# Layer-1 routing: draining the per-tile slot-index partial sums from PSUM while attention and expert fillers share the same banks

A Trainium2 kernel in Tile, reviewed for correctness before it was run.

## The reference

~~~python
import numpy as np
import jax
import jax.numpy as jnp
def _softmax(x, axis=-1):
    return jax.nn.softmax(x, axis=axis)
def _gelu(x):
    return jax.nn.gelu(x, approximate=True)
def _silu(x):
    return jax.nn.silu(x)
def _sigmoid(x):
    return jax.nn.sigmoid(x)
def _layernorm(x, axis=-1, eps=1e-05):
    m = jnp.mean(x, axis=axis, keepdims=True)
    v = jnp.var(x, axis=axis, keepdims=True)
    return (x - m) / jnp.sqrt(v + eps)
def _scatter_add(tgt, idx, src, axis=0):
    return tgt.at[idx].add(src)
def _segment_sum(src, seg, n):
    return jax.ops.segment_sum(src, seg, n)
kernel_name = 'mk_prb_d2_jaxref_r8_2739e7'
def setup_inputs(seed: int=0):
    np.random.seed(seed)
    _w = jnp.asarray
    def _L0_attn_setup():
        import jax, jax.numpy as jnp
        import numpy as np
        B, S, H = (4, 256, 256)
        key = jax.random.key(seed)
        k1, k2, k3 = jax.random.split(key, 3)
        xav_qkv = float(np.sqrt(6.0 / (H + 3 * H)))
        xav_out = float(np.sqrt(6.0 / (H + H)))
        return {'hidden_states': jax.random.normal(k1, (B, S, H), dtype=jnp.float32), 'w_qkv': jax.random.uniform(k2, (3 * H, H), minval=-xav_qkv, maxval=xav_qkv, dtype=jnp.float32), 'b_qkv': jnp.zeros((3 * H,), dtype=jnp.float32), 'w_out': jax.random.uniform(k3, (H, H), minval=-xav_out, maxval=xav_out, dtype=jnp.float32), 'b_out': jnp.zeros((H,), dtype=jnp.float32)}
    _L0_attn_in = _L0_attn_setup()
    def _L0_ffn_setup():
        import jax, jax.numpy as jnp
        import numpy as np
        TOP_K = 4
        key = jax.random.key(seed)
        ks = jax.random.split(key, 8)
        B, S, H, E, F = (1, 256, 256, 16, 176)
        Fs = 2 * F
        s = 0.02
        return {'hidden_states': jax.random.normal(ks[0], (B, S, H), jnp.float32), 'gate_weight': jax.random.normal(ks[1], (E, H), jnp.float32) * s, 'w_gate': jax.random.normal(ks[2], (E, H, F), jnp.float32) * s, 'w_up': jax.random.normal(ks[3], (E, H, F), jnp.float32) * s, 'w_down': jax.random.normal(ks[4], (E, F, H), jnp.float32) * s, 'ws_gate': jax.random.normal(ks[5], (H, Fs), jnp.float32) * s, 'ws_up': jax.random.normal(ks[6], (H, Fs), jnp.float32) * s, 'ws_down': jax.random.normal(ks[7], (Fs, H), jnp.float32) * s}
    _L0_ffn_in = _L0_ffn_setup()
    def _L1_attn_setup():
        import math
        import jax, jax.numpy as jnp
        import numpy as np
        MODEL_DIM = 256
        N_HEADS = 32
        N_GROUPS = 8
        R = N_HEADS // N_GROUPS
        HEAD_DIM = MODEL_DIM // N_HEADS
        KV_DIM = MODEL_DIM // R
        B, S = (1, 256)
        key = jax.random.key(seed)
        k1, k2, k3 = jax.random.split(key, 3)
        scale = 0.02
        return {'x': jax.random.normal(k1, (B, S, MODEL_DIM), dtype=jnp.float32), 'w_qkv': jax.random.normal(k2, (MODEL_DIM + 2 * KV_DIM, MODEL_DIM), dtype=jnp.float32) * scale, 'b_qkv': jnp.zeros((MODEL_DIM + 2 * KV_DIM,), dtype=jnp.float32), 'w_out': jax.random.normal(k3, (MODEL_DIM, MODEL_DIM), dtype=jnp.float32) * scale, 'b_out': jnp.zeros((MODEL_DIM,), dtype=jnp.float32)}
    _L1_attn_in = _L1_attn_setup()
    def _L1_ffn_setup():
        import jax, jax.numpy as jnp
        import numpy as np
        NUM_ROUTED = 7
        TOP_K = 3
        D = 256
        H = 256
        B, S = (4, 256)
        def _expert_ffn(x, w1, wg, w2):
            return jax.nn.silu(x @ w1) * (x @ wg) @ w2
        key = jax.random.key(seed)
        ks = jax.random.split(key, 8)
        s = 0.02
        return {'x': jax.random.normal(ks[0], (B, S, D), jnp.float32), 'W1': jax.random.normal(ks[1], (NUM_ROUTED, D, H), jnp.float32) * s, 'Wg': jax.random.normal(ks[2], (NUM_ROUTED, D, H), jnp.float32) * s, 'W2': jax.random.normal(ks[3], (NUM_ROUTED, H, D), jnp.float32) * s, 'Ws1': jax.random.normal(ks[4], (D, H), jnp.float32) * s, 'Wsg': jax.random.normal(ks[5], (D, H), jnp.float32) * s, 'Ws2': jax.random.normal(ks[6], (H, D), jnp.float32) * s, 'gate_w': jax.random.normal(ks[7], (D, NUM_ROUTED), jnp.float32) * s, 'gate_b': jnp.zeros((NUM_ROUTED,), jnp.float32), 'biases': jnp.zeros((NUM_ROUTED,), jnp.float32)}
    _L1_ffn_in = _L1_ffn_setup()
    _d = {'L0_attn_hidden_states': _L0_attn_in['hidden_states'], 'L0_attn_w_qkv': _L0_attn_in['w_qkv'], 'L0_attn_b_qkv': _L0_attn_in['b_qkv'], 'L0_attn_w_out': _L0_attn_in['w_out'], 'L0_attn_b_out': _L0_attn_in['b_out'], 'L0_ffn_gate_weight': _L0_ffn_in['gate_weight'], 'L0_ffn_w_gate': _L0_ffn_in['w_gate'], 'L0_ffn_w_up': _L0_ffn_in['w_up'], 'L0_ffn_w_down': _L0_ffn_in['w_down'], 'L0_ffn_ws_gate': _L0_ffn_in['ws_gate'], 'L0_ffn_ws_up': _L0_ffn_in['ws_up'], 'L0_ffn_ws_down': _L0_ffn_in['ws_down'], 'L1_attn_w_qkv': _L1_attn_in['w_qkv'], 'L1_attn_b_qkv': _L1_attn_in['b_qkv'], 'L1_attn_w_out': _L1_attn_in['w_out'], 'L1_attn_b_out': _L1_attn_in['b_out'], 'L1_ffn_W1': _L1_ffn_in['W1'], 'L1_ffn_Wg': _L1_ffn_in['Wg'], 'L1_ffn_W2': _L1_ffn_in['W2'], 'L1_ffn_Ws1': _L1_ffn_in['Ws1'], 'L1_ffn_Wsg': _L1_ffn_in['Wsg'], 'L1_ffn_Ws2': _L1_ffn_in['Ws2'], 'L1_ffn_gate_w': _L1_ffn_in['gate_w'], 'L1_ffn_gate_b': _L1_ffn_in['gate_b'], 'L1_ffn_biases': _L1_ffn_in['biases']}
    _x0 = _d['L0_attn_hidden_states']
    _d['L0_attn_hidden_states'] = jax.random.normal(jax.random.fold_in(jax.random.key(seed), 1), (4, 512, 256), dtype=_x0.dtype)
    del _x0
    return _d
def reference(L0_attn_hidden_states, L0_attn_w_qkv, L0_attn_b_qkv, L0_attn_w_out, L0_attn_b_out, L0_ffn_gate_weight, L0_ffn_w_gate, L0_ffn_w_up, L0_ffn_w_down, L0_ffn_ws_gate, L0_ffn_ws_up, L0_ffn_ws_down, L1_attn_w_qkv, L1_attn_b_qkv, L1_attn_w_out, L1_attn_b_out, L1_ffn_W1, L1_ffn_Wg, L1_ffn_W2, L1_ffn_Ws1, L1_ffn_Wsg, L1_ffn_Ws2, L1_ffn_gate_w, L1_ffn_gate_b, L1_ffn_biases):
    def _L0_attn_ref(hidden_states, w_qkv, b_qkv, w_out, b_out):
        import jax, jax.numpy as jnp
        import numpy as np
        B, S, H = (4, 256, 256)
        Bc, Sc, Hc = hidden_states.shape
        scaling = jnp.sqrt(jnp.asarray(Hc, hidden_states.dtype))
        qkv = jnp.einsum('bsh,oh->bso', hidden_states, w_qkv) + b_qkv
        q, k, v = jnp.split(qkv, 3, axis=-1)
        scores = jnp.einsum('bqh,bkh->bqk', q, k) / scaling
        probs = jax.nn.softmax(scores, axis=-1)
        context = jnp.einsum('bqk,bkh->bqh', probs, v)
        out = jnp.einsum('bsh,oh->bso', context, w_out) + b_out
        return out
    def _L0_ffn_ref(hidden_states, gate_weight, w_gate, w_up, w_down, ws_gate, ws_up, ws_down):
        import jax, jax.numpy as jnp
        import numpy as np
        TOP_K = 4
        B, S, H = hidden_states.shape
        E = gate_weight.shape[0]
        x = hidden_states.reshape(-1, H)
        T = x.shape[0]
        logits = jnp.einsum('th,eh->te', x.astype(jnp.float32), gate_weight.astype(jnp.float32))
        probs = jax.nn.softmax(logits, axis=1)
        top_vals, top_idx = jax.lax.top_k(probs, TOP_K)
        dense_w = jnp.zeros((T, E), probs.dtype).at[jnp.arange(T)[:, None], top_idx].add(top_vals)
        g = jnp.einsum('th,ehf->tef', x, w_gate)
        u = jnp.einsum('th,ehf->tef', x, w_up)
        a = jax.nn.silu(g) * u
        routed = jnp.einsum('te,tef,efh->th', dense_w.astype(x.dtype), a, w_down)
        shared = jnp.einsum('tf,fh->th', jax.nn.silu(x @ ws_gate) * (x @ ws_up), ws_down)
        out = (routed + shared).reshape(B, S, H)
        return out
    def _L1_attn_ref(x, w_qkv, b_qkv, w_out, b_out):
        import math
        import jax, jax.numpy as jnp
        import numpy as np
        MODEL_DIM = 256
        N_HEADS = 32
        N_GROUPS = 8
        R = N_HEADS // N_GROUPS
        HEAD_DIM = MODEL_DIM // N_HEADS
        KV_DIM = MODEL_DIM // R
        B, S = (1, 256)
        Bx, Sx, _ = x.shape
        fused = x @ w_qkv.T + b_qkv
        q = fused[..., :MODEL_DIM]
        k = fused[..., MODEL_DIM:MODEL_DIM + KV_DIM]
        v = fused[..., MODEL_DIM + KV_DIM:]
        q = q.reshape(Bx, Sx, N_GROUPS, R, HEAD_DIM).transpose(0, 2, 3, 1, 4)
        k = k.reshape(Bx, Sx, N_GROUPS, HEAD_DIM).transpose(0, 2, 1, 3)
        v = v.reshape(Bx, Sx, N_GROUPS, HEAD_DIM).transpose(0, 2, 1, 3)
        sim = jnp.einsum('bgrsd,bgtd->bgrst', q, k) / math.sqrt(HEAD_DIM)
        attn = jax.nn.softmax(sim, axis=-1)
        out = jnp.einsum('bgrst,bgtd->bgrsd', attn, v)
        out = out.transpose(0, 3, 1, 2, 4).reshape(Bx, Sx, MODEL_DIM)
        return out @ w_out.T + b_out
    def _L1_ffn_ref(x, W1, Wg, W2, Ws1, Wsg, Ws2, gate_w, gate_b, biases):
        import jax, jax.numpy as jnp
        import numpy as np
        NUM_ROUTED = 7
        TOP_K = 3
        D = 256
        H = 256
        B, S = (4, 256)
        def _expert_ffn(x, w1, wg, w2):
            return jax.nn.silu(x @ w1) * (x @ wg) @ w2
        output = _expert_ffn(x, Ws1, Wsg, Ws2)
        gate_logits = x @ gate_w + gate_b
        gate_probas = jax.nn.softmax(gate_logits, axis=-1)
        biased_probas = gate_probas + biases
        _, topk_idxs = jax.lax.top_k(biased_probas, TOP_K)
        topk_probas = jnp.take_along_axis(gate_probas, topk_idxs, axis=-1)
        topk_probas = topk_probas / jnp.sum(topk_probas, axis=-1, keepdims=True)
        for e in range(NUM_ROUTED):
            w_e = jnp.sum(topk_probas * (topk_idxs == e), axis=-1)
            output = output + _expert_ffn(x, W1[e], Wg[e], W2[e]) * w_e[..., None]
        return output
    x = L0_attn_hidden_states
    xn = _layernorm(x, axis=-1)
    x = x + _L0_attn_ref(xn, L0_attn_w_qkv, L0_attn_b_qkv, L0_attn_w_out, L0_attn_b_out) + _L0_ffn_ref(xn, L0_ffn_gate_weight, L0_ffn_w_gate, L0_ffn_w_up, L0_ffn_w_down, L0_ffn_ws_gate, L0_ffn_ws_up, L0_ffn_ws_down)
    xn = _layernorm(x, axis=-1)
    x = x + _L1_attn_ref(xn, L1_attn_w_qkv, L1_attn_b_qkv, L1_attn_w_out, L1_attn_b_out) + _L1_ffn_ref(xn, L1_ffn_W1, L1_ffn_Wg, L1_ffn_W2, L1_ffn_Ws1, L1_ffn_Wsg, L1_ffn_Ws2, L1_ffn_gate_w, L1_ffn_gate_b, L1_ffn_biases)
    return x
_drawn_inputs = setup_inputs
def setup_inputs(seed=0):
    import zlib
    import numpy as np
    out = dict(_drawn_inputs(seed))
    spreads = {'L0_attn_b_qkv': (0.0, 0.1),
     'L0_attn_b_out': (0.0, 0.1),
     'L1_attn_b_qkv': (0.0, 1.817),
     'L1_attn_b_out': (0.0, 0.591),
     'L1_ffn_gate_b': (0.0, 0.8),
     'L1_ffn_biases': (0.0, 0.8)}
    factors = {'L0_ffn_gate_weight': 8.0,
     'L0_ffn_w_gate': 8.0,
     'L0_ffn_w_up': 8.0,
     'L0_ffn_w_down': 8.0,
     'L0_ffn_ws_gate': 2.97,
     'L0_ffn_ws_up': 2.939,
     'L0_ffn_ws_down': 2.932,
     'L1_attn_w_qkv': 17.948,
     'L1_ffn_W1': 5.845,
     'L1_ffn_Wg': 5.753,
     'L1_ffn_W2': 5.754,
     'L1_ffn_Ws1': 3.45,
     'L1_ffn_Wsg': 3.402,
     'L1_ffn_Ws2': 3.412,
     'L1_ffn_gate_w': 8.0,
     'L1_attn_w_out': 3.074}
    for name, (base, spread) in spreads.items():
        noise = np.random.default_rng([zlib.crc32(name.encode()), seed]).standard_normal(out[name].shape)
        drawn = base * np.exp(spread * noise) if base else spread * noise
        out[name] = jnp.asarray(drawn.astype(out[name].dtype))
    for name, factor in factors.items():
        out[name] = (out[name] * factor).astype(out[name].dtype)
    return out
~~~

## The kernel before

This version deadlocked:

~~~text
DeadlockException: Deadlock detected!
Tile ix1_4_5231 (needed by I-5232, InstMatmult from kernel.py::1088) is waiting for a slot of tag 'f' of pool 'a1p' (bufs=2); all of that tag's slots are held by ix1_3_5221, py3_1_5212.
Tile col1_6_5269 (needed by I-5270, InstTensorScalarPtr from kernel.py::1072) is waiting for a slot of tag 'col' of pool 'rt1b' (bufs=4); all of that tag's slots are held by col1_2_5190, col1_3_5217, col1_4_5227, col1_5_5259.
If the tiles on a line above must be live at the same time, raise bufs= for their tag or give some of them another tag.
  line 1392, in kernel: with _tile.TileContext(nc) as tc:
~~~

Parts that the change does not touch are left out, as marked.

~~~python
import math
from contextlib import ExitStack
from itertools import chain, cycle
import concourse.bass as bass
import concourse.tile as tile
from concourse import mybir
from concourse.bass import ds, ts
from concourse.masks import make_identity
from concourse._compat import with_exitstack
F32 = mybir.dt.float32
I32 = mybir.dt.int32
AF = mybir.ActivationFunctionType
ALU = mybir.AluOpType
AX = mybir.AxisListType
PSUM = bass.MemoryType.PSUM
DRAM = bass.MemoryType.DRAM
ENG = mybir.EngineType
P = 128
B, S, H = 4, 512, 256
NQ = S // P
HC = H // P
EPS = 1e-5
# ... lines 23 to 26 left out
NT = B * NQ
NS0 = (NT * P * K0 + E0 * (P - 1)) // P
RG = 4
G1, RR1, D1 = 8, 4, 8
ST = 32
KV1 = G1 * D1
NU = G1 * RR1 // 4
# ... lines 34 to 36 left out
VG = KV1 + E1
# ... lines 38 to 64 left out
):
    nc = tc.nc
    const = ctx.enter_context(tc.tile_pool(name="const", bufs=1))
    keep = ctx.enter_context(tc.tile_pool(name="keep", bufs=1))
    xs = [keep.tile([P, NQ, H], F32, tag=f"x{b}", name=f"x{b}") for b in range(B)]
    xnT = [keep.tile([P, HC, S], F32, tag=f"xnT{b}", name=f"xnT{b}") for b in range(B)]
# ... lines 71 to 73 left out
    ident = const.tile([P, P], F32, tag="ident", name="ident")
    make_identity(nc, ident)
    def rows(pool, src: bass.AP, name: str, dma=None):
        n = src.shape[0]
        t = pool.tile([P, n], F32, tag=name, name=name)
        (dma or nc.sync).dma_start(out=t, in_=src.partition_broadcast(P))
        return t
    def whole(pool, src: bass.AP, name: str, dma=None):
        t = pool.tile([P, src.shape[0] // P, src.shape[1]], F32, tag=name, name=name)
        (dma or nc.sync).dma_start(out=t, in_=src.rearrange("(c p) n -> p c n", p=P))
        return t
    def plain(pool, src: bass.AP, name: str, dma=None):
        t = pool.tile(list(src.shape), F32, tag=name, name=name)
        (dma or nc.sync).dma_start(out=t, in_=src)
        return t
    stats = [const.tile([P, B * NQ, 2], F32, tag=f"mv{i}", name=f"mv{i}") for i in range(2)]
    def moments(layer: int, b: int, pool, tiles=range(NQ)):
        for t in tiles:
            st = pool.tile([P, nc.vector.BN_STATS_DIM], F32, tag="st", name=f"st{layer}_{b}_{t}")
            nc.vector.bn_stats(out=st, in_=xs[b][:, t, :])
            nc.vector.bn_aggr(out=stats[layer][:, b * NQ + t, :], in_=st)
    def scales(layer: int, at: int, n: int, pool):
        rstd = pool.tile([P, n], F32, tag="rstd", name=f"rstd{layer}_{at}")
        nc.vector.tensor_scalar(rstd, stats[layer][:, at : at + n, 1], EPS, None, ALU.add)
        nc.scalar.activation(rstd, rstd, AF.Sqrt)
        nc.vector.reciprocal(rstd, rstd)
# ... lines 100 to 109 left out
    def biased(b: int, bo):
        nc.gpsimd.tensor_tensor(
            xs[b], xs[b], bo.unsqueeze(1).to_broadcast([P, NQ, H]), ALU.add
        )
    def counting(pool, n: int, step: int, own: int, name: str):
        t = pool.tile([P, n], F32, tag=name, name=name)
# ... lines 116 to 129 left out
    def triangle(pool):
        ones = pool.tile([P, P], F32, tag="ones", name="ones")
        nc.gpsimd.memset(ones, 1.0)
        before = pool.tile([P, P], F32, tag="before", name="before")
# ... lines 134 to 143 left out
    def summed(pool, src, n: int, inner: int, name: str):
        bufs = []
        for i in range(2):
            t = pool.tile([P, (8 + n) * inner], F32, tag=f"sum{i}", name=f"{name}{i}")
# ... lines 148 to 151 left out
        for i, d in enumerate(steps):
            x, y = bufs[i % 2], bufs[1 - i % 2]
            nc.vector.tensor_tensor(
                y[:, 8 * inner :],
                x[:, 8 * inner :],
                x[:, (8 - d) * inner : (8 - d + n) * inner],
                ALU.add,
            )
        return bufs[len(steps) % 2][:, 8 * inner :]
    def top_of(pool, keys, n: int, pads: int, k: int, low: float, lower: float):
        top = pool.tile([P, NT, 8], F32, tag="top", name=f"top{n}")
# ... lines 163 to 167 left out
        rest = pool.tile([P, NT, n + pads], F32, tag="rest", name=f"rest{n}")
# ... lines 169 to 177 left out
        mask = pool.tile([P, NT, n], F32, tag="mask", name=f"mask{n}")
# ... lines 179 to 182 left out
    ):
# ... lines 184 to 186 left out
        total = pool.tile([P, E], F32, tag="total", name=f"total{E}")
        nc.vector.tensor_copy(total, upto[:, (NT - 1) * E : NT * E])
        pos = pool.tile([P, NT, E], F32, tag="pos", name=f"pos{E}")
        pflat = pos.rearrange("p t e -> p (t e)")
        nc.vector.tensor_tensor(pflat, upto, flat, ALU.subtract)
        nc.vector.tensor_tensor(pflat, pflat, cnt[:, 1, :], ALU.add)
        yield
        more = pool.tile([P, E, NT], F32, tag="more", name=f"more{E}")
# ... lines 195 to 200 left out
        need = pool.tile([P, E], F32, tag="need", name=f"need{E}")
# ... lines 202 to 204 left out
        base = pool.tile([P, E], F32, tag="base", name=f"base{E}")
        nc.vector.tensor_tensor(base, end, need, ALU.subtract)
        nc.vector.tensor_scalar(base, base, float(P), None, ALU.mult)
        yield
        of = pool.tile([P, NS], F32, tag="of", name=f"of{E}")
        half = (NS + 1) // 2
        for at in (0, half):
            n = min(half, NS - at)
            past = pool.tile([P, half, E], F32, tag="past", name=f"past{E}_{at}")
# ... lines 214 to 222 left out
        yield
        nc.vector.tensor_tensor(pos, pos, base.unsqueeze(1).to_broadcast([P, NT, E]), ALU.add)
        nc.vector.tensor_tensor(pos, pos, mask, ALU.mult)
        nc.vector.tensor_tensor(won, won, mask, ALU.mult)
        if E == E1:
            ws = pool.tile([P, NT], F32, tag="ws", name="ws")
# ... lines 229 to 232 left out
        ith = [pool.tile([P, NT, 8 + E], F32, tag=f"ith{i}", name=f"ith{E}_{i}") for i in range(2)]
# ... lines 234 to 237 left out
        for i, d in enumerate(steps):
            x, y = ith[i % 2], ith[1 - i % 2]
            nc.vector.tensor_tensor(y[:, :, 8:], x[:, :, 8:], x[:, :, 8 - d : 8 - d + E], ALU.add)
        ith = ith[len(steps) % 2]
        yield
        spot = pool.tile([P, NT, K], F32, tag="spot", name=f"spot{E}")
        for k in range(K):
            for src, dst in ((pos, spot), (won, share)):
                sel = pool.tile([P, NT, E], F32, tag="sel", name=f"sel{E}_{k}", bufs=2)
# ... lines 247 to 253 left out
        for i, (op, n) in enumerate(((ALU.arith_shift_right, 7), (ALU.bitwise_and, P - 1))):
            pi = pool.tile([P, NT, K], I32, tag="pi", name=f"pi{E}_{i}", bufs=2)
            nc.vector.tensor_scalar(pi, place, n, None, op)
            pf = kept.tile([P, NT, K], F32, tag=f"pf{i}", name=f"pf{E}_{i}")
            nc.vector.tensor_copy(pf, pi)
            part.append(pf)
        return part
    def softmax(lg, n: int, pool, name: str, nq: int = NQ):
        mx = pool.tile([P, nq], F32, tag="mx", name=f"mx{name}")
        nc.vector.reduce_max(out=mx, in_=lg, axis=AX.X)
        d = pool.tile([P, nq, n], F32, tag="sd", name=f"sd{name}")
        nc.vector.tensor_tensor(d, lg, mx.unsqueeze(2).to_broadcast([P, nq, n]), ALU.subtract)
        nc.scalar.activation(d, d, AF.Exp)
        sm = pool.tile([P, nq], F32, tag="sm", name=f"sm{name}")
# ... lines 268 to 270 left out
    dram = ctx.enter_context(tc.tile_pool(name="dram", bufs=1, space=DRAM))
    xn_rows = dram.tile([NT * P, H], F32, tag="xn_rows", name="xn_rows")
    y_rows = dram.tile([NS0 * P, H], F32, tag="y_rows", name="y_rows")
    xn1_rows = dram.tile([NT * P, H], F32, tag="xn1_rows", name="xn1_rows")
    y1_rows = dram.tile([NS1 * P, H], F32, tag="y1_rows", name="y1_rows")
    place = keep.tile([P, NT, K0], I32, tag="place", name="place")
    share = keep.tile([P, NT, K0], F32, tag="share", name="share")
    with tc.tile_pool(name="w0", bufs=1, side="right") as w0:
# ... lines 279 to 281 left out
        wvg = w0.tile([P, HC, H + E0], F32, tag="wvg", name="wvg")
# ... lines 283 to 289 left out
        we = w0.tile([P, E0 * W0P], F32, tag="we", name="we")
# ... lines 291 to 293 left out
        wvg1s = const.tile([P, HC, VG], F32, tag="wvg1s", name="wvg1s")
# ... lines 295 to 306 left out
        idx = w0.tile([P, NS0], I32, tag="idx", name="idx")
        off = w0.tile([P, NS0], I32, tag="off", name="off")
        with tc.tile_pool(name="rt", bufs=1) as rt, tc.tile_pool(name="a0", bufs=2) as a0, tc.tile_pool(
            name="a0p", bufs=2, space=PSUM
        ) as a0p, tc.manual_schedule(engines={ENG.PE, ENG.DVE, ENG.Activation}):
            bvb = rt.tile([P, HC, P], F32, tag="sel", name="bvb", bufs=2)
            nc.vector.tensor_copy(bvb, bvc.unsqueeze(2).to_broadcast([P, HC, P]))
            def normal(b: int, t: int, rstd):
                xn = w0.tile([P, H], F32, tag="xg", name=f"xn0_{b}_{t}", bufs=8)
                centred(0, b, t, rstd[:, t : t + 1], xn, nc.gpsimd, xn_rows)
                return xn
            def turn_token(b: int, t: int, xn):
                pt = a0p.tile([P, HC, P], F32, tag="pt", name=f"ptn0_{b}_{t}")
# ... lines 320 to 323 left out
            for i in range(HC):
                pp = a0p.tile([P, H], F32, tag="pp", name=f"pvo{i}")
# ... lines 326 to 330 left out
            pp = a0p.tile([P, H], F32, tag="pp", name="pbo")
            for c in range(HC):
                nc.tensor.matmul(
                    pp, bvb[:, c, :], wo[:, c, :], start=c == 0, stop=c == HC - 1
                )
            nc.vector.tensor_tensor(bo, bo, pp, ALU.add)
            va = a0.tile([P, NT, H + E0], F32, tag="va", name="va", bufs=1)
            def values0(b: int):
                for t in range(NQ):
                    pp = a0p.tile([P, H + E0], F32, tag="pp", name=f"pv{b}_{t}")
# ... lines 341 to 363 left out
            def route():
# ... lines 365 to 367 left out
                WP = E0 + 8 - K0
                pr = rt.tile([P, NT, WP], F32, tag="pr", name="pr0")
# ... lines 370 to 373 left out
                cnt = a0p.tile([P, 2, NT * E0], F32, tag="r", name="cnt", bufs=1)
# ... lines 375 to 380 left out
                ix = a0p.tile([P, NS0], F32, tag="r", name="ix", bufs=1)
                held = {}
                def equal(t: int):
                    row = rt.tile([P, K0, P], F32, tag="row", name=f"row{t}", bufs=2)
# ... lines 385 to 390 left out
                    col = rt.tile([P, K0, NS0], F32, tag="col", name=f"col{t}", bufs=3)
# ... lines 392 to 401 left out
                for t in range(NT + 1):
                    if t < NT:
                        equal(t)
                    if t > 0:
                        row, col = held.pop(t - 1)
                        for k in range(K0):
                            nc.tensor.matmul(
                                ix,
                                row[:, k, :],
                                col[:, k, :],
# ... lines 412 to 414 left out
                    yield
                nc.vector.tensor_copy(idx, ix)
                yield
            qk, ready, probs = {}, {}, {}
            def queries_keys(b: int, oc: int):
                if oc == 0:
                    qk[b] = a0.tile([P, 2 * HC, S], F32, tag="qk", name=f"qk{b}")
                pp = a0p.tile([P, S], F32, tag="pp", name=f"pqk{b}_{oc}")
# ... lines 423 to 427 left out
            def scores0(b: int, t: int):
                sc = a0p.tile([P, S], F32, tag="sc", name=f"sc{b}_{t}")
# ... lines 430 to 438 left out
            def exponentials0(b: int, t: int, sc):
                nm = a0.tile([P, 1], F32, tag="nm", name=f"nm{b}_{t}")
                nc.vector.reduce_max(out=nm, in_=sc, axis=AX.X)
                nc.vector.tensor_scalar(nm, nm, -1.0 / math.sqrt(H), None, ALU.mult)
                pr = a0.tile([P, S], F32, tag="pr", name=f"pr{b}_{t}")
                sm = a0.tile([P, 1], F32, tag="sm", name=f"sm{b}_{t}", bufs=4)
# ... lines 445 to 448 left out
            def turned(b: int, t: int, pr):
                pt = a0p.tile([P, NQ, P], F32, tag="pt", name=f"pt{b}_{t}")
                for k in range(NQ):
                    nc.tensor.transpose(pt[:, k, :], pr[:, ts(k, P)], ident)
                pT = a0.tile([P, NQ, P], F32, tag="pT", name=f"pT{b}_{t}")
                nc.scalar.copy(pT, pt)
                return pT
            def output0(b: int, t: int, pT, sm):
                pp = a0p.tile([P, H], F32, tag="po", name=f"po{b}_{t}", bufs=1)
# ... lines 458 to 466 left out
                xt = xs[b][:, t, :]
                nc.vector.scalar_tensor_tensor(xt, pp, sm, xt, ALU.mult, ALU.add)
            for oc in range(2 * HC):
                queries_keys(0, oc)
            routing = route()
            for i in range(NT + 2):
# ... lines 473 to 475 left out
                for _ in range(2):
                    next(routing, None)
                if i < NT:
                    ready[i] = exponentials0(b, t, sc)
# ... lines 480 to 486 left out
                for _ in range(2):
                    next(routing, None)
            for _ in routing:
                pass
        qs, ks, vs, mxs = [], [], [], []
        hp = ctx.enter_context(tc.tile_pool(name="hp", bufs=1))
        place1 = hp.tile([P, NT, K1], I32, tag="place1", name="place1")
        share1 = hp.tile([P, NT, K1], F32, tag="share1", name="share1")
        idx1 = hp.tile([P, NS1], I32, tag="idx1", name="idx1")
        off1 = hp.tile([P, NS1], I32, tag="off1", name="off1")
        va1 = hp.tile([P, NT, VG], F32, tag="va1", name="va1")
        def head_rows(i: int, pool):
            q = pool.tile([P, NU, S], F32, tag=f"q{i}", name=f"q1_{i}")
# ... lines 500 to 502 left out
        for i in range(2):
            k = hp.tile([P, 2, 2, S], F32, tag=f"k{i}", name=f"k1_{i}")
            v = hp.tile([P, NQ, G1, ST], F32, tag=f"v{i}", name=f"v1_{i}")
# ... lines 506 to 510 left out
        for i in range(3):
            m = hp.tile([P, ST], F32, tag=f"mx{i}", name=f"mx1_{i}")
# ... lines 513 to 515 left out
        s0 = turns.enter_context(tc.tile_pool(name="s0", bufs=1))
        sgus = whole(s0, sgu0, "sgus")
        sds = s0.tile([P, len(SCH0), H], F32, tag="sds", name="sds")
        for j, (at, n) in enumerate(SCH0):
            nc.sync.dma_start(out=sds[0:n, j, :], in_=sd0[ds(at, n), :])
        with tc.tile_pool(name="m0", bufs=3) as m0, tc.tile_pool(
            name="m0p", bufs=2, space=PSUM, reuse_waits="tile"
        ) as m0p, tc.manual_schedule(engines={ENG.PE, ENG.DVE, ENG.Activation}):
            regs, xT, acts, actT = {}, {}, {}, {}
            def turn(s: int):
                xg = w0.tile([P, H], F32, tag="xg", name=f"xg{s}", bufs=8)
                nc.gpsimd.indirect_dma_start(
                    out=xg,
                    out_offset=None,
                    in_=xn_rows[:, :],
                    in_offset=bass.IndirectOffsetOnAxis(ap=idx[:, s : s + 1], axis=0),
                )
                pt = m0p.tile([P, HC, P], F32, tag="px", name=f"px{s}")
                for c in range(HC):
                    nc.tensor.transpose(pt[:, c, :], xg[:, ts(c, P)], ident)
                xT[s] = m0.tile([P, HC, P], F32, tag="xT", name=f"xT{s}")
                nc.scalar.copy(xT[s], pt)
            def gate_up(s: int):
# ... lines 539 to 549 left out
                pg = m0p.tile([P, 2 * F0], F32, tag="pg", name=f"pg{s}")
# ... lines 551 to 559 left out
                sg = m0.tile([P, F0], F32, tag="sg", name=f"sg{s}")
                nc.scalar.activation(sg, pg[:, 0:F0], AF.Silu)
                acts[s] = m0.tile([P, F0], F32, tag="a", name=f"a{s}")
                nc.vector.tensor_tensor(acts[s], sg, pg[:, F0 : 2 * F0], ALU.mult)
            def turn_back(s: int):
                pt = m0p.tile([P, 2, P], F32, tag="pa", name=f"pa{s}")
# ... lines 566 to 568 left out
                actT[s] = m0.tile([P, 2, P], F32, tag="aT", name=f"aT{s}")
                nc.vector.tensor_copy(actT[s][0:F0H], pt[0:F0H])
            def down(s: int):
                py = m0p.tile([P, H], F32, tag="py", name=f"py{s}")
# ... lines 573 to 581 left out
                y = m0.tile([P, H], F32, tag="y", name=f"y{s}")
# ... lines 583 to 588 left out
    w1t = ctx.enter_context(tc.tile_pool(name="w1", bufs=1, side="right"))
    ew = w1t.tile([P, (E1 + 1) * W1E], F32, tag="ew", name="ew")
# ... lines 591 to 594 left out
    with tc.tile_pool(
        name="a1", bufs=2, side="right", reuse_waits="tile"
    ) as a1, tc.tile_pool(
        name="a1p", bufs=1, space=PSUM, reuse_waits="tile"
    ) as a1p:
        def filler(shape, name: str):
            return a1p.tile(shape, F32, tag="f", name=name, bufs=2)
        def gate_bank(shape, name: str):
            return a1p.tile(shape, F32, tag="g", name=name)
        soon, looping = [], False
        def after(f):
            if looping:
                soon.append(f)
            else:
                f()
        def project(b: int):
            xT = xnT[b]
            q, k = qs[b % 2], ks[b % 2]
            qc = a1.tile([P, HC, S], F32, tag="qc", name=f"qc{b}", bufs=1)
            kc = a1.tile([KV1, S], F32, tag="kc", name=f"kc{b}", bufs=1)
# ... lines 615 to 653 left out
        def head_values(b: int):
            nc.gpsimd.tensor_tensor(
# ... lines 656 to 659 left out
                .to_broadcast([P, NQ, G1, D1]),
                ALU.add,
            )
        def heads(b: int):
# ... lines 664 to 677 left out
        def score_max(b: int, u: int, t: int, s0: int, spare: bool):
# ... lines 679 to 681 left out
            else:
                pa = a1p.tile([P, 2, S], F32, tag="pa", name=f"pa{b}_{u}_{t}_{s0}")
                pas = [pa[:, i, :] for i in range(2)]
            for i in range(2):
# ... lines 686 to 693 left out
                )
            return pas if spare else pa
        def take_max(g: int, t: int, s0: int, pa):
            m = mxs[g % 3][:, 0:16].rearrange("p (s t) -> p s t", t=NQ)
            if isinstance(pa, list):
                for i in range(2):
                    nc.vector.reduce_max(
                        out=m[:, s0 + i, t : t + 1], in_=pa[i], axis=AX.X
                    )
            else:
                nc.vector.reduce_max(out=m[:, s0 : s0 + 2, t], in_=pa, axis=AX.X)
        def shift(g: int, b: int, u: int):
            mt = a1.tile([P, ST], F32, tag="mt", name=f"mt{b}_{u}", bufs=2)
# ... lines 707 to 716 left out
        def score(b: int, u: int, kc: int, s0: int, bank):
            q, k = qs[b % 2], ks[b % 2]
            pbs = []
            for s in (s0, s0 + 1):
                at = s * ST
                tag, bufs = next(bank)
                pb = a1p.tile([P, S], F32, tag=tag, name=f"pb{b}_{u}_{kc}_{s}", bufs=bufs)
# ... lines 724 to 733 left out
        def exponentials(b: int, u: int, kc: int, s0: int, pbs):
            out = {}
            for i, pb in enumerate(pbs):
                ex = a1.tile([P, S], F32, tag="ex", name=f"ex{b}_{u}_{kc}_{s0 + i}", bufs=EX)
# ... lines 738 to 751 left out
        def context(b: int, u: int, po, cr, sums):
            r, half = u // 2, u % 2
            o = a1.tile([P, S], F32, tag="o", name=f"o{b}_{u}")
            nc.scalar.copy(o, po)
            n = P // 8
            for s in range(4):
# ... lines 758 to 761 left out
                )
                queue = nc.scalar if (b, u) == units[-1] else nc.sync
                queue.dma_start(out=cr[to, half, :], in_=o[s * ST : s * ST + D1, :])
        def quotients(b: int, r: int, sums, to):
            if r == 0:
                to.append(a1.tile([P, HC, S], F32, tag="den", name=f"den{b}", bufs=1))
            den = to[1]
            nc.vector.reciprocal(sums, sums)
            q = dram.tile([2, 4, S], F32, tag="quot", name=f"quot{b}_{r}", bufs=2)
# ... lines 771 to 778 left out
        def project_tile(b: int, t: int, cr, pp):
# ... lines 780 to 783 left out
            xt = xs[b][:, t, :]
            after(lambda: nc.vector.tensor_tensor(xt, xt, pp, ALU.add))
        missing = {b: 2 for b in range(B - 1)}
        def leaves(b: int):
# ... lines 788 to 790 left out
        def project_out(b: int, held):
# ... lines 792 to 795 left out
            for t in range(NQ):
                project_tile(b, t, cr, filler([P, H], f"po1_{b}_{t}"))
                yield
            after(lambda: leaves(b))
        def gated(name: str, h, g, a):
            n = h.shape[-1]
            th = a1.tile([P, S], F32, tag="th", name=f"th{name}")[:, 0:n]
            nc.scalar.activation(th, h, AF.Tanh, scale=0.5)
            def products():
                nc.vector.scalar_tensor_tensor(th, th, 1.0, h, ALU.add, ALU.mult)
                nc.vector.scalar_tensor_tensor(a, th, 0.5, g, ALU.mult, ALU.mult)
            after(products)
        def shared1(b: int):
            at = E1 * W1E
            a = a1.tile([P, HC, S], F32, tag="a", name=f"a1_{b}", bufs=1)
            for f in range(F1 // P):
                ps = []
                for which in range(2):
                    ps.append((filler if which else gate_bank)([P, S], f"ph{b}_{f}_{which}"))
                    for c in range(HC):
                        nc.tensor.matmul(
# ... lines 817 to 826 left out
            for t in range(NQ):
# ... lines 828 to 836 left out
                xt = xs[b][:, t, :]
                after(lambda xt=xt, py=py: nc.vector.tensor_tensor(xt, xt, py, ALU.add))
                yield
        def slots1():
            regs, rows, xT, aT, acts = {}, {}, {}, {}, {}
            def gather(s: int):
                if s >= NS1:
                    return
                rows[s] = a1.tile([P, H], F32, tag="xn", name=f"xg1_{s}", bufs=3)
                nc.gpsimd.indirect_dma_start(
                    out=rows[s],
                    out_offset=None,
                    in_=xn1_rows[:, :],
                    in_offset=bass.IndirectOffsetOnAxis(ap=idx1[:, s : s + 1], axis=0),
                )
            def turn(s: int, src, to, tag: str, bufs: int):
# ... lines 853 to 855 left out
                to[s] = a1.tile([P, HC, P], F32, tag=tag, name=f"{tag}{s}", bufs=bufs)
# ... lines 857 to 861 left out
            def down(s: int):
# ... lines 863 to 872 left out
                y = a1.tile([P, H], F32, tag="y", name=f"y1_{s}")
# ... lines 874 to 880 left out
            for s in range(NS1 + 1):
# ... lines 882 to 892 left out
                for c in range(HC):
# ... lines 894 to 903 left out
                    if c == 0:
                        tokens(s + 1)
                    elif s > 0:
                        turn(s - 1, acts.pop(s - 1), aT, "aT", 1)
                    if c == HC - 1 and s < NS1:
                        acts[s] = a1.tile([P, F1], F32, tag="act", name=f"act{s}", bufs=1)
# ... lines 910 to 915 left out
        def combine1():
            todo = [(b, t, k) for b in (B - 1, *range(B - 1)) for t in range(NQ) for k in range(K1)]
            held = {}
            def gather(j: int):
                b, t, k = todo[j]
                held[j] = a1.tile([P, H], F32, tag="xn", name=f"yk1_{j}", bufs=3)
                nc.gpsimd.indirect_dma_start(
                    out=held[j],
                    out_offset=None,
                    in_=y1_rows[:, :],
                    in_offset=bass.IndirectOffsetOnAxis(
# ... lines 927 to 932 left out
            for j, (b, t, k) in enumerate(todo):
# ... lines 934 to 936 left out
                nc.vector.scalar_tensor_tensor(
                    xt, held.pop(j), share1[:, b * NQ + t, k : k + 1], xt, ALU.mult, ALU.add
                )
                if b < B - 1 and (t, k) == (NQ - 1, K1 - 1):
                    leaves(b)
                yield
        def shared_pieces():
            for b in range(B):
                a = [a1.tile([P, S], F32, tag="ex", name=f"as{b}_{j}", bufs=EX) for j in range(3)]
                for j, (at, n) in enumerate(SCH0):
                    ps = []
                    for i in range(2):
                        ps.append(
                            a1p.tile([P, S], F32, tag="po" if i else "g", name=f"ps{b}_{j}_{i}")
                            if j == 1
                            else filler([P, S], f"ps{b}_{j}_{i}")
                        )
                        for c in range(HC):
# ... lines 955 to 961 left out
                    sg = a1.tile([P, S], F32, tag="th", name=f"sgs{b}_{j}")
# ... lines 963 to 965 left out
                for t in range(NQ):
                    py = a1p.tile([P, H], F32, tag=("po", "g")[t % 2], name=f"pys{b}_{t}")
                    for j, (_, n) in enumerate(SCH0):
# ... lines 969 to 974 left out
                        )
                    nc.vector.tensor_tensor(xs[b][:, t, :], xs[b][:, t, :], py, ALU.add)
                    yield
        def combine0():
            def gather(yk, j: int):
                t, k = divmod(2 * j, K0)
                for i in range(2):
                    nc.gpsimd.indirect_dma_start(
                        out=yk[:, i, :],
                        out_offset=None,
                        in_=y_rows[:, :],
                        in_offset=bass.IndirectOffsetOnAxis(
# ... lines 987 to 993 left out
            def issue(j: int):
                if j < half:
                    yk = a1.tile([P, 2, H], F32, tag="ex", name=f"yk{j}", bufs=EX)
                    rows[j] = gather(yk, j)
                elif j < n and j % 2 == 0:
                    tag = ("qc", "den")[j // 2 % 2]
                    yk = a1.tile([P, 2, S], F32, tag=tag, name=f"yk{j}", bufs=1)
# ... lines 1001 to 1006 left out
            for j in range(n):
                issue(j + ahead)
                t, k = divmod(2 * j, K0)
                yk = rows.pop(j)
                xt = xs[t // NQ][:, t % NQ, :]
                for i in range(2):
                    nc.vector.scalar_tensor_tensor(
                        xt, yk[:, i, :], share[:, t, k + i : k + i + 1], xt, ALU.mult, ALU.add
                    )
                yield
        def normal1(b: int, t: int, rstd):
            xn = a1.tile([P, H], F32, tag="xn", name=f"xn1_{b}_{t}", bufs=3)
            centred(1, b, t, rstd, xn, nc.sync, xn1_rows)
            return xn
        def turn_token1(b: int, t: int, xn):
            across(b, t, xn, filler([P, HC, P], f"ptn1_{b}_{t}"))
        def route1(kept):
            turns = ExitStack()
            rt = turns.enter_context(tc.tile_pool(name="rt1a", bufs=1))
            lane, slot, tok, full = numbers(kept, NS1)
            ones, before = triangle(rt)
            yield
            lb = rt.tile([P, NT, E1], F32, tag="lb", name="lb1")
            nc.vector.tensor_tensor(
                lb, va1[:, :, KV1:VG], gb1s.unsqueeze(1).to_broadcast([P, NT, E1]), ALU.add
            )
            e, rs = softmax(lb, E1, rt, "1", NT)
            yield
            pr = rt.tile([P, NT, E1], F32, tag="pr", name="pr1")
            nc.vector.tensor_tensor(pr, e, rs, ALU.mult)
            pads = 8 - K1
            bp = rt.tile([P, NT, E1 + pads], F32, tag="bp", name="bp1")
            nc.gpsimd.memset(bp[:, :, E1 : E1 + pads], PAD1)
            nc.vector.tensor_tensor(
                bp[:, :, 0:E1], pr, eb1s.unsqueeze(1).to_broadcast([P, NT, E1]), ALU.add
            )
            yield
            mask = yield from top_of(rt, bp, E1, pads, K1, PAD1, PAD1)
            flat = mask.rearrange("p t e -> p (t e)")
            yield
            pc = filler([P, 2, NT * E1], "cnt1")
            nc.tensor.matmul(pc[:, 0, :], ones, flat, start=True, stop=True)
            nc.tensor.matmul(pc[:, 1, :], before, flat, start=True, stop=True)
            yield
            cnt = rt.tile([P, 2, NT * E1], F32, tag="cnt", name="cnt1s")
            nc.vector.tensor_copy(cnt, pc)
            yield
            part = yield from spots(
                rt, kept, E1, K1, NS1, W1E, mask, pr, cnt, slot, full, place1, share1, off1
            )
            yield
            turns.close()
            rt = turns.enter_context(tc.tile_pool(name="rt1b", bufs=1))
            ix = kept.tile([P, NS1], F32, tag="ix", name="ix1")
            held = {}
            def equal(t: int):
                row = rt.tile([P, K1, P], F32, tag="row", name=f"row1_{t}", bufs=3)
                nc.vector.tensor_tensor(
                    row,
                    lane.unsqueeze(1).to_broadcast([P, K1, P]),
                    part[1][:, t, :].unsqueeze(2).to_broadcast([P, K1, P]),
                    ALU.is_equal,
                )
                col = rt.tile([P, K1, NS1], F32, tag="col", name=f"col1_{t}", bufs=4)
                for k in range(K1):
                    nc.gpsimd.tensor_scalar(
                        col[:, k, :],
                        slot,
                        part[0][:, t, k : k + 1],
                        tok[:, t : t + 1],
                        ALU.is_equal,
                        ALU.mult,
                    )
                held[t] = row, col
            for t in range(NT + 2):
                if t < NT:
                    equal(t)
                if t > 1:
                    pi = filler([P, NS1], f"ix1_{t}")
                    row, col = held.pop(t - 2)
                    for k in range(K1):
                        nc.tensor.matmul(
                            pi, row[:, k, :], col[:, k, :], start=k == 0, stop=k == K1 - 1
                        )
                    if t == 2:
                        after(lambda: nc.vector.tensor_copy(ix, pi))
                    else:
                        after(lambda pi=pi: nc.vector.tensor_tensor(ix, ix, pi, ALU.add))
                yield
            yield
            nc.vector.tensor_copy(idx1, ix)
            turns.close()
            yield
        def banks(b: int, u: int, t: int):
            pa = a1p.tile([P, 2, S], F32, tag="pa", name=f"pa{b}_{u}_{t}_0")
            return [pa[:, 0, :], pa[:, 1, :]] + [
                a1p.tile([P, S], F32, tag="pb", name=f"pb{b}_{u}_{t}_{s}", bufs=2)
                for s in (2, 3)
            ], pa
        units = [(b, u) for b in range(B) for u in range(NU)]
        AHEAD = 2
        EX = 8
        with tc.manual_schedule(engines={ENG.PE, ENG.DVE, ENG.Activation}):
            beside = chain(
                ((2.2 if x is None else x) for x in shared_pieces()),
                ((1.6 if x is None else x) for x in shared1(0)),
            )
            sums0 = combine0()
            now, joined = 0.0, -1
            def spend(us: float):
                nonlocal now, joined
                now += us
                while joined < NT * K0 // 2 and now >= 8.0 + GAP * joined:
                    next(sums0, None)
                    joined += 1
            def fill(n: int = 1):
                for _ in range(n):
                    spend(next(beside, 0.0))
            GAP = 4.2
            spend(0.0)
            while joined < 8:
                fill()
            moments(1, 0, a1)
            fill()
            rstd = scales(1, 0, NQ, a1)
            expert_weights(E1, 1)
            fill()
            for t in range(NQ):
                xn = normal1(0, t, rstd[:, t : t + 1])
                fill()
                turn_token1(0, t, xn)
            for _ in project(0):
                spend(1.7)
            fill()
            values_gate(0)
            spend(3.8)
            head_values(0)
            fill()
            def second():
                while joined < 16:
                    yield
                moments(1, 1, a1)
                yield
                rstd = scales(1, NQ, NQ, a1)
                yield
                for t in range(NQ):
                    xn = normal1(1, t, rstd[:, t : t + 1])
                    yield
                    turn_token1(1, t, xn)
                values_gate(1)
                spend(3.8)
            one = second()
            for g in range(AHEAD):
                b, u = units[g]
                for t in range(NQ):
                    out, pa = banks(b, u, t)
                    for s in range(4):
                        nc.tensor.matmul(
                            out[s],
                            qs[0][s * ST : (s + 1) * ST, u, ts(t, P)],
                            ks[0][s * ST : (s + 1) * ST, 0, u % 2, :],
                            start=True,
# ... lines 1169 to 1177 left out
                    fill()
                    next(one, None)
                shift(g, b, u)
            for _ in one:
# ... lines 1182 to 1186 left out
            def before_second():
                nonlocal routed
                turns = ExitStack()
                rt = turns.enter_context(tc.tile_pool(name="rt1", bufs=1))
                for b in (2, 3):
# ... lines 1192 to 1205 left out
                    values_gate(b)
                    ready.add(b)
                    yield
                yield from route1(rt)
# ... lines 1210 to 1213 left out
                head_rows(1, ctx.enter_context(tc.tile_pool(name="q1", bufs=1)))
# ... lines 1215 to 1226 left out
            held = {}
            late = None
            step, waiting = 0, []
            todo, last = [], []
# ... lines 1231 to 1233 left out
            def until(n: int):
                while step < n:
                    yield
            def chore(lists=None):
                while waiting and waiting[0][0] <= step:
                    waiting.pop(0)[1]()
# ... lines 1240 to 1242 left out
            for g, (b, u) in enumerate(units):
                if u == 0:
                    held[b] = [a1.tile([P, HC, S], F32, tag="cr", name=f"cr{b}")]
                    if b == 0:
                        todo.append(before_second())
                    else:
                        if b + 1 < B:
                            todo.append(heads(b + 1))
                        todo.append(until(step + 12))
                        todo.append(project_out(b - 1, held.pop(b - 1)))
                if u % 2 == 0:
                    sums = a1.tile([P, ST], F32, tag="sums", name=f"sums{b}_{u}")
                ahead = g + AHEAD
                nxt = units[ahead] if ahead < len(units) else None
                po = None
                for t in range(NQ):
                    exs = {}
                    if nxt:
                        for first, second in ((0, 2), (2, 0)):
# ... lines 1262 to 1266 left out
                            pa = score_max(*nxt, t, first, spare and step % 2)
                            pbs = score(b, u, t, second, more if spare else usual)
                            take_max(ahead, t, first, pa)
                            while soon:
                                soon.pop(0)()
                            exs.update(exponentials(b, u, t, second, pbs))
                            if first == 0 and late is not None:
                                late()
                            next(pieces, None)
                            if b == 0 and step > 6:
                                chore()
                            step += 1
                    else:
                        chore()
                        out, _ = banks(b, u, t)
# ... lines 1282 to 1294 left out
                        for _ in range(2):
                            next(pieces, None)
                        chore([last])
                        step += 2
                    if t == 0:
                        po = a1p.tile([P, S], F32, tag="po", name=f"po{b}_{u}")
                    def late(b=b, u=u, t=t, po=po, exs=exs, sums=sums, to=held[b]):
                        values(b, u, t, po, exs)
                        if t == NQ - 1:
                            context(b, u, po, to[0], sums)
                            if u % 2:
                                waiting.append(
                                    (step + 6, lambda: quotients(b, u // 2, sums, to))
                                )
                if nxt:
# ... lines 1310 to 1327 left out
            for t in range(NQ):
                pp = a1p.tile([P, H], F32, tag="pb", name=f"po1_{b}_{t}", bufs=2)
                project_tile(b, t, cr, pp)
                nc.sync.dma_start(out=out_view[b][:, t, :], in_=xs[b][:, t, :])
def _laid_out(d):
# ... lines 1333 to 1340 left out
    def both(routed, shared):
        return np.concatenate([routed, shared[None]], axis=0)
    hg = np.concatenate(
        [both(d["L1_ffn_W1"], d["L1_ffn_Ws1"]), both(d["L1_ffn_Wg"], d["L1_ffn_Wsg"])], axis=2
# ... lines 1345 to 1377 left out
def kernel(**inputs):
# ... lines 1379 to 1384 left out
    for i, a in enumerate(_laid_out({k: _np.asarray(v) for k, v in inputs.items()})):
        a = _np.ascontiguousarray(a)
        arrays[f"in_{i}_dram"] = a
        args.append(
            nc.dram_tensor(f"in_{i}_dram", a.shape, mybir.dt.from_np(a.dtype), kind="ExternalInput").ap()
        )
    args.append(nc.dram_tensor("out_0_dram", (B, S, H), F32, kind="ExternalOutput").ap())
# ... lines 1392 to 1396 left out
~~~

## The change

The loop in `route1` builds the token index of each expert slot from one-hot matmuls, one PSUM partial per token tile, summed into the SBUF tile `ix`. The change software-pipelines the drain. Each trip adds the previous trip's partial on the vector engine directly, before it takes a new `filler` bank, instead of queueing the add in `soon` for the next attention step. One extra trip drains the last partial, and `idx1` is then cast from the finished sum.

~~~diff
--- before.py
+++ after.py
@@ -1077,24 +1077,24 @@
                         ALU.is_equal,
                         ALU.mult,
                     )
                 held[t] = row, col
-            for t in range(NT + 2):
+            pi = None
+            for t in range(NT + 3):
                 if t < NT:
                     equal(t)
-                if t > 1:
+                if t == 3:
+                    nc.vector.tensor_copy(ix, pi)
+                elif t > 3:
+                    nc.vector.tensor_tensor(ix, ix, pi, ALU.add)
+                if 2 <= t < NT + 2:
                     pi = filler([P, NS1], f"ix1_{t}")
                     row, col = held.pop(t - 2)
                     for k in range(K1):
                         nc.tensor.matmul(
                             pi, row[:, k, :], col[:, k, :], start=k == 0, stop=k == K1 - 1
                         )
-                    if t == 2:
-                        after(lambda: nc.vector.tensor_copy(ix, pi))
-                    else:
-                        after(lambda pi=pi: nc.vector.tensor_tensor(ix, ix, pi, ALU.add))
-                yield
-            yield
+                yield
             nc.vector.tensor_copy(idx1, ix)
             turns.close()
             yield
         def banks(b: int, u: int, t: int):
~~~

## The check

The check is the build for the chip, then a run in the instruction-level simulator with its race detector on. The run must end, and the outputs must be finite and agree with the reference within bounds. The ways it can end:

A. it passes
B. a data race: two accesses to the same memory (SBUF, PSUM or DRAM) that nothing orders, a PSUM bank conflict among them
C. a semaphore race: a wait that different increments can meet, or an increment or clear that is not ordered with a wait and can change what the wait sees
D. deadlock or hang: instructions wait on each other for ever, whether the build finds the cycle, the simulator stops, or the run times out
E. NaN or inf turns up in an output or on the way
F. wrong values: finite, but they differ from the reference by more than the check allows
G. a read of memory that was never written or still holds another tile's data, or an access out of bounds
H. the build refuses the kernel: no space, an operand or instruction that the hardware rules do not allow, or a check of the builder such as low-precision accumulation
I. the chip stops the program with an error

## The review, before the run

**Slots of tag `f` (2 buffers): the main risk.** PE, DVE and Activation run in program order. A build deadlock over this tag therefore needs a tile whose slot is freed only by an instruction emitted later.

The tile numbers in the report show what happened before. `py3_1` (5212), `ix1_3` (5221) and `ix1_4` (5231) were emitted with no score work between them, so the route generator advances twice between two flushes of `soon`. Three `f` tiles were then live against two slots. Both pending adds sat behind a `take_max` that needs PE work after `ix1_4`.

Replayed with the new code:
- `next(pieces, None)` emits `py3_1`, whose add waits in `soon`. One `f` slot is taken.
- Trip 3: `nc.vector.tensor_copy(ix, pi)` drains `ix1_2`, then `ix1_3` takes the second slot.
- Trip 4: `nc.vector.tensor_tensor(ix, ix, pi, ALU.add)` drains `ix1_3` before `pi = filler(...)`, so `ix1_4` takes that slot. Still two live.
- Next step: the flush after `take_max` frees `py3_1`, `py3_2` takes its slot, and `ix1_4` stays until trip 5 drains it.

The peak is two. The route keeps at most one slot at a step boundary, and the piece keeps the other. A `ph` piece also takes one filler; its partner uses `gate_bank`. `cnt1` already holds a filler across a yield in the same way, and the old build scheduled past it.

**`row` (3) and `col` (4).** `row1_t` needs `row1_{t-3}` freed, and its reader is `ix1_{t-1}`, emitted one trip earlier. `col1_t` needs `col1_{t-4}`, read by `ix1_{t-2}`. DVE meets the row comparison before the drain in each trip, but both wait only on PE work of earlier trips. There is no cycle. The `col` wait in the old report was a consequence of the blocked matmul.

**Loop bounds.** NT is 16. Partials are made for t = 2..17, which are 16 pops of `held` 0..15. Drains run for t = 3..18: one copy and fifteen adds. At t = 18 the guard `2 <= t < NT + 2` is false, so nothing new is allocated and `pi` is still `ix1_17`. There were 18 + 1 yields before the `idx1` copy and there are 19 now, so the work behind the route keeps its place.

**Ordering of `ix` and `idx1`.** `ix` is first written by the copy at t = 3, so no add reads unwritten bytes. All its writers and `tensor_copy(idx1, ix)` are on DVE in emitted order, and Tile tracks the dependencies. The last add is now always emitted before the cast; the queued form relied on a flush falling between them. No lambda captures `pi` any longer.

**PSUM rules.** Each partial is [128, 54] fp32 and fits one bank. Tags f 2, g 1, pa 2, pb 2 and po 1 make eight banks. `start=k == 0` opens each group, and no other group is open in that bank. By the PSUM page of the Trainium skill, the first matmul's flag clears the whole bank's written bits, so stale bits cannot leak in.

**Numerics.** The partials hold token numbers below 2048 from one-hot products, and each slot gets at most one nonzero term. The sums are exact in fp32.

**Build and space.** Tile shapes, pools and operand kinds are unchanged. The old kernel traced to the end and failed only on leaving the TileContext.

**Least trust.** The unseen definition of `spare` (before `score_max(*nxt, t, first, spare and step % 2)`) and the `more` bank list matter most. If they took two `f` tiles while a route partial is live, the build would deadlock again. The name suggests they apply only once the fillers are idle. The code after this loop was also never scheduled successfully in the old version, so an independent fault there is possible.

Chances: A 76%, B 3%, C 1%, D 11%, E 1%, F 4%, G 2%, H 1%, I 1%.

Forecast: A

## The result

The version passed the check. It also gave the right result on a Trainium2 chip.

## Why

**What the earlier failure shows.** In code order `py3_1` (5212) comes first, then `ix1_3` (5221), then `ix1_4` (5231). The first two held both slots of tag `f`, and the first matmul into `ix1_4` waited for one of them.

Both holders could be freed only by adds queued through `after`. The queue is flushed by `soon.pop(0)()`, which comes after `take_max(ahead, t, first, pa)` in a step. The nine numbers between `ix1_3` and `ix1_4` are just what the three matmuls of trip 3 and the row and column work of trip 4 take up, `col1_4` (5227) among them, so trips 3 and 4 were emitted together with no flush between them.

The next `take_max` reads scores that PE makes after the `ix1_4` matmuls. PE stood at `ix1_4`, so DVE could not pass `take_max` to reach the adds that would free a slot. This takes PE and DVE to keep code order, as `tc.manual_schedule(engines={ENG.PE, ENG.DVE, ENG.Activation})` indicates.

The second line of the report follows from the first. `col1_6` needed the slot of `col1_2`, whose reader is the blocked `ix1_4` group, by `held.pop(t - 2)`.

**Why the slots now suffice.** On trip 4, `nc.vector.tensor_tensor(ix, ix, pi, ALU.add)` is emitted directly and ahead of `pi = filler([P, NS1], f"ix1_{t}")`. It needs only the `ix1_3` matmuls and earlier DVE work, with no later `take_max` in between.

The slot of `ix1_3` therefore comes free although `py3_1` still holds the other. `ix1_4` fits, PE goes on, `take_max` runs, and the flush then frees `py3_1`. The change touches only this loop, the line before it and the `yield` after it, and the deadlock is gone.

**Why every partial is counted.** `range(NT + 3)` gives trips 0 to 18. Matmuls run on trips 2 to 17, which pop tiles 0 to 15. Drains run on trips 3 to 18, one copy and fifteen adds.
- With `range(NT + 2)` the partial `ix1_17` would never be added, and the last token tile would be missing from `idx1` (not run).
- Without the upper bound in `2 <= t < NT + 2`, trip 18 would pop a key that `held` does not have (not run).
- An add on trip 3 in place of the copy would read `ix` before its first write (not run).

**Why `idx1` is complete.** The copy, the adds and `nc.vector.tensor_copy(idx1, ix)` stand on DVE in code order. In the old form the last add reached DVE ahead of that cast only if a flush fell at one of the two yields between them, the loop's last and the extra one. The number of yields ahead of that copy is 19 in both versions, so later work of the generator keeps its place.

**Why `row` and `col` do not block.** `row1_t` reuses the slot of `row1_{t-3}`, read on trip t-1. `col1_t` reuses that of `col1_{t-4}`, read on trip t-2. Both readers are earlier in code.

**What is not settled.** The change both drops the queue and moves the drain one trip later. No run separates the two. A direct add in the same trip as its matmuls might also have avoided the cycle, at the price of DVE waiting for PE in each trip (not run). The pass shows that the rest of the steps, including any where `spare` holds, also fit the two `f` slots, but the lines that set `spare` are left out.

## On a chip

The version gave the right result on the chip, so little is left open here. The adds into `ix` can be back-to-back DVE updates of one tile from trip 16 on, where no row comparison stands between them: the VectorE page of the Trainium skill (DVE Perf Modes) says a same-engine read after a write can see stale data on trn2 unless something orders it. Here Tile is relied on for that ordering, and how the simulator models the case is not shown.

## The review in hindsight

The forecast was right. The deciding step was the replay from the tile numbers in the old report: "Three `f` tiles were then live against two slots", followed by the count that trip 4 now drains `ix1_3` before `ix1_4` asks for a slot. Explaining the `col` wait as a consequence kept it from being taken for a second fault.

One step was firmer than the print allows. "Each partial is [128, 54] fp32" takes NS1 to follow the formula shown for NS0, though the line defining NS1 is left out.

The opening rule, that a deadlock over the tag "needs a tile whose slot is freed only by an instruction emitted later", was rightly put as a needed condition, and it is not enough alone. DVE could run an add emitted later than the PE wait if nothing ahead of it on DVE waited for that PE work. What closed the old cycle was the `take_max` in front of the flush, which the review also named.

The place marked as least trusted, `spare`, did no harm.

## What to carry to other kernels

When work that frees a PSUM slot is put on a queue and flushed later, find what stands ahead of the flush on the same engine. If that needs another engine to get past a tile waiting for the slot, both engines keep code order and no other slot of the tag can come free, the build deadlocks. Count live tiles of the tag between two flushes, with every generator that can advance there. When the drain moves one trip later, recount the first trip, the last trip and the bound on the producing branch.
